# A change to a kernel

A Trainium2 kernel in raw Bass for eight cores. Each change is traced through the code before it is run; then its result is given, and at the end why.

## The inputs

From the reference program:

~~~python
kernel_name = 'mk_sandwich_d1_jaxref_r8_15f12c'
~~~

The reference program's inputs, by name, type and shape, before any split over the cores:

~~~text
L0_attn_x: float32 [4, 1024, 128]
L0_attn_Wqkv_w: float32 [384, 128]
L0_attn_Wqkv_b: float32 [384]
L0_attn_gn_w: float32 [128]
L0_attn_gn_b: float32 [128]
L0_attn_out_w: float32 [128, 128]
L0_attn_out_b: float32 [128]
L0_ffn_Wqkv: float32 [6, 128, 3072]
L0_ffn_q_scale: float32 [6, 64]
L0_ffn_k_scale: float32 [6, 64]
L0_ffn_Wo: float32 [6, 1024, 128]
L0_ffn_ln_g: float32 [6, 128]
L0_ffn_ln_b: float32 [6, 128]
L0_ffn_W1: float32 [6, 128, 682]
L0_ffn_b1: float32 [6, 682]
L0_ffn_W2: float32 [6, 341, 128]
L0_ffn_b2: float32 [6, 128]
~~~

## The kernel

This version passes the check below. Parts that the changes do not touch are left out, as marked.

~~~python
from contextlib import ExitStack
import numpy as np
import concourse.bass as bass
# ... lines 4 to 9 stand in the diff
B, S, D = 4, 1024, 128
P = 128
DEPTH = 6
HEADS, DH, WIN = 16, 64, 32
INNER = HEADS * DH
HALF = DH // 2
HID = int(D * 4 * 2 / 3)
HCH = [(c, min(128, HID - c)) for c in range(0, HID, 128)]
# ... lines 18 to 24 stand in the diff
L = TILES * P
HALO = DEPTH * (WIN + 2)
TAIL = L - HALO
# ... lines 28 to 31 left out
QUADS = 4
QH = HEADS // QUADS
QC = QH * DH
UL = TILES * QUADS
UNITS = DEPTH * UL
WINDOWS = P // WIN
GK = 2 * WIN
VC = 2 * (DH + 1)
# ... lines 40 to 46 stand in the diff
FT = max(len(c) for c in CHUNKS) * P
FTT = FT // P
def chunk_slot(f):
    l, c = divmod(f, NCH)
# ... lines 51 to 57 left out
def kernel_program(nc, x, wkv_t, bkv, wq_t, bq, gn_w, gn_b, wo_t, bo,
                   Wqkv, q_scale, k_scale, Wo, ln_g, ln_b, W1, b1, W2, b2,
                   rotary, band, ident_dram, block_in, seam_in, v_dram, out):
    with ExitStack() as ctx:
        def sb(name, shape, dtype=F32):
            return ctx.enter_context(nc.sbuf_tensor(name, shape, dtype))
        def sem(name):
            return ctx.enter_context(nc.semaphore(name))
        def sems(names):
            return [sem(name) for name in names.split()]
        def psum(name, banks):
            return ctx.enter_context(nc.psum_tensor(name, [P, banks * 512], F32))
        low = [psum(f"bank{i}", 1)[:] for i in range(3)]
        pair = psum("bank3_4", 2)
        high = [psum(f"bank{i}", 1)[:] for i in range(5, 8)]
# ... lines 73 to 82 stand in the diff
        resid = sb("resid", [P, ALL_TILES, D])
        ident = sb("ident", [P, P])
        block = sb("block", [P, 2, P])
        half_neg = sb("half_neg", [P, 2 * QH])
        seam = sb("seam", [P, 1])
# ... lines 88 to 91 left out
        bo_sb = sb("bo_sb", [P, D])
# ... lines 93 to 104 left out
        ln_mv = sb("ln_mv", [P, ALL_TILES, 2])
        ln_var = sb("ln_var", [P, ALL_TILES])
        ln_rs = sb("ln_rs", [P, ALL_TILES])
# ... lines 108 to 127 stand in the diff
        rot = rot_memory[:].rearrange("p (r c h d) -> p r c h d", r=ROT_RING, c=2, h=2 * QH)
        q_sb = sb("q_sb", [P, Q_RING, 2, P])
        k_sb = sb("k_sb", [P, QUADS, 2, WIN + L])
        zeros = sb("zeros", [WIN, VC])
        raw = sb("raw", [P, RAW_RING, 2, 2, DH + 1])
# ... lines 133 to 139 stand in the diff
        oT = sb("oT", [P, O_RING, 2 * P])
        fstat = sb("fstat", [P, FTT, 6])
        fmv = sb("fmv", [P, FTT, 2])
        fvar = sb("fvar", [P, FTT])
# ... lines 144 to 165 stand in the diff
        (a_mean_ps, a_mean, a_sq, a_var_ps, a_var, a_rs, a_scale, a_shift, a_gn) = sems(
            "a_mean_ps a_mean a_sq a_var_ps a_var a_rs a_scale a_shift a_gn")
        a_out_ps, a_out, a_ln2, a_x1, a_xn2, a_xn2T_ps, a_x = sems("a_out_ps a_out a_ln2 a_x1 a_xn2 a_xn2T_ps a_x")
        proj_done, v_done, qkT_done, s_done, pT_done, o_done, oT_done, y_done = sems(
# ... lines 170 to 198 stand in the diff
        def unit(n, lag):
            return n - lag if 0 <= n - lag < UNITS else None
        def parts(u):
            return u // UL, u % UL // QUADS, u % QUADS
        def through(n, lag):
            return min(max(n - lag + 1, 0), UNITS)
        def chunk(n, lag):
            return CHUNK_AT.get(n - lag)
        def result(n, stage):
            return next((c for c, slot in enumerate(RESULT_SLOTS[stage]) if slot == n), None)
        def f_ps(f):
            return F_PS if f < DEPTH * NCH - 1 else SO_PS
        def chunk_columns(f):
            tiles = CHUNKS[f % NCH]
            return tiles[0] * P, len(tiles)
# ... lines 214 to 216 left out
        LOCAL = [range(0, 1), range(1, TILES)]
        blk = ctx.enter_context(nc.Block())
        @blk.sync
        def _(sp):
            def row(v, n):
                return v.rearrange("(a n) -> a n", a=1).broadcast_to([P, n])
            def col(v):
                return v.rearrange("(n a) -> n a", a=1)
# ... lines 225 to 228 left out
            sp.dma_start(ident[:], ident_dram).then_inc(ident_in, 16)
            load_x(1)
            for dst, src in ((wkv_sb[:], wkv_t), (wq_sb[:], wq_t), (bkv_sb[:], row(bkv, 2 * D)), (cols[:, 0:1], col(bq))):
# ... lines 232 to 271 stand in the diff
                sp.wait_ge(v_kept, u + 1)
                sp.dma_start(v_dram[j, :, WIN + t * P:WIN + (t + 1) * P, :].rearrange("g n c -> n g c"),
                             raw[:, u % RAW_RING].rearrange("p g c d -> p g (c d)")).then_inc(done, 16)
            def lay_values(u):
                t, j = u % UL // QUADS, u % QUADS
                done, _ = laid(u)
                sp.wait_ge(*stored(u))
                wait(sp, o_done, u - V_RING + 1)
                for g in range(2):
                    keys = bass.AP(tensor=v_dram.tensor, offset=(2 * j + g) * (WIN + L) * VC + t * P * VC,
# ... lines 282 to 311 left out
        def _(dve):
            def ln_stats(tile, call, halves, arrived=None):
# ... lines 314 to 325 left out
                for h, half in enumerate(halves):
                    dve.wait_ge(ln_mv_done, first + h + 1)
                    dve.tensor_scalar(ln_var[:, half[0]:half[-1] + 1], ln_mv[:, half[0]:half[-1] + 1, 1], EPS, None,
                                      ALU.add).then_inc(ln_var_done, 1)
            def ln_scale(dst, tile, call, halves, done):
                for h, half in enumerate(halves):
                    dve.wait_ge(ln_rs_done, LN_CALLS[call] + h + 1)
                    for i in half:
                        last = dve.tensor_scalar(dst(i), tile(i), ln_mv[:, i, 0:1], ln_rs[:, i:i + 1],
                                                 ALU.subtract, ALU.mult)
                    last.then_inc(done, 1)
# ... lines 337 to 357 stand in the diff
            for i in range(ALL_TILES // 2):
# ... lines 359 to 372 stand in the diff
                make_table(0, t)
            dve.wait_ge(a_var_ps, 1)
            dve.tensor_scalar(gstat[:, 1:2], bank[7][:, 0:1], EPS, None, ALU.add).then_inc(a_var, 1)
            dve.wait_ge(a_rs, 1)
            dve.tensor_tensor(gstat[:, 3:4], gstat[:, 2:3], cols[:, 1:2], ALU.mult).then_inc(a_scale, 1)
            dve.wait_ge(a_scale, 1)
            dve.scalar_tensor_tensor(out=gstat[:, 4:5], in0=gstat[:, 3:4], scalar=gstat[:, 0:1],
                                     in1=cols[:, 2:3], op0=ALU.mult, op1=ALU.add).then_inc(a_shift, 1)
# ... lines 381 to 388 left out
            def out_residual(h):
                here = slice(LOCAL[h][0], LOCAL[h][-1] + 1)
# ... lines 391 to 403 left out
            def window(g, step):
                l, t = divmod(g, TILES)
                side = g % 2
                columns = X[:, WIN + t * P:WIN + (t + 1) * P]
                if step == 0:
                    if l == 0:
                        dve.wait_ge(a_x, 1 if t == 0 else 2)
# ... lines 411 to 417 stand in the diff
                    dve.tensor_tensor(xw[:, side, 1], columns, xw[:, side, 0], ALU.subtract).then_inc(xw_ready, 1)
            dve.wait_ge(a_x, 1)
            clear_seam()
# ... lines 421 to 465 left out
            def result_sum(c):
                ln_scale(tile_of(scaled), result_tile(c), ("final", c), [CHUNKS[c]], z_ln)
                here = slice(CHUNKS[c][0], CHUNKS[c][-1] + 1)
                dve.wait_ge(z_ln, c + 1)
                dve.tensor_tensor(result_sb[:, here, :], scaled[:, here, :], resid[:, here, :], ALU.add).then_inc(z_out, 1)
            def write_y(u):
                g = u // QUADS
                c = g % TILES * P
                dve.wait_ge(y_done, g + 1)
                dve.tensor_tensor(Y[0:64, c:c + P], Y_PS[0:64, 0:P], X[0:64, WIN + c:WIN + c + P], ALU.add)
# ... lines 476 to 501 stand in the diff
                tab = tables[:, l % 2, t]
                heads = QK_PS.rearrange("p (s h d) -> p s h d", s=2, h=QH)
                cos_sin = rot[:, r].rearrange("p c (s h) d -> p c s h d", s=2)
                dve.wait_ge(square_done, u + 1)
# ... lines 506 to 516 stand in the diff
                dve.tensor_tensor(heads[:, 0], heads[:, 0],
                                  tab[:, 0, 0, None, :].broadcast_to([P, QH, DH]), ALU.mult).then_inc(qcos_done, 1)
                dve.wait_ge(qcos_done, u + 1)
                dve.tensor_tensor(cos_sin[:, 0, 0], heads[:, 0], cos_sin[:, 1, 0], ALU.add).then_inc(qsum_done, 1)
            def sum_squares(u):
                dve.wait_ge(square_done, u + 1)
                dve.tensor_reduce(sumsq[:, u % ROT_RING, 0, :], square[:], AX.X, ALU.add).then_inc(ssq_done, 1)
                dve.wait_ge(ssq_done, u + 1)
                dve.tensor_scalar(sumsq[:, u % ROT_RING, 1, :], sumsq[:, u % ROT_RING, 0, :], 1e-24, None,
                                  ALU.max).then_inc(floor_done, 1)
            for n in range(SLOTS):
                l_now, _, j_now = parts(n)
                if n < len(steps := (out_stats, out_residual, layers_input)):
# ... lines 530 to 535 stand in the diff
                    write_y(u)
                if (f := chunk(n, 1)) is not None:
                    stats(f)
# ... lines 539 to 552 left out
                if next_window:
                    window(n // QUADS + 1, 0)
                if (u := unit(n, 0)) is not None:
                    rotate(u)
                if next_window:
# ... lines 558 to 568 stand in the diff
                    normalize(f)
# ... lines 570 to 579 stand in the diff
                        for j, s in pieces(n, ROUND_SLOTS):
                            round_weights(l_now + 1, j, s)
                if (c := result(n, "stats")) is not None and c > 0:
# ... lines 583 to 585 left out
        def _(pool):
            def ln_pow(call, halves):
                for h, half in enumerate(halves):
                    here = slice(half[0], half[-1] + 1)
                    pool.wait_ge(ln_var_done, LN_CALLS[call] + h + 1)
# ... lines 591 to 598 stand in the diff
            pool.memset(k_sb[:, :, :, 0:WIN], 0.0).then_inc(memory_set, 1)
            pool.memset(zeros[:], 0.0).then_inc(memory_set, 1)
            pool.memset(raw[:, :, :, :, DH:DH + 1], 1.0).then_inc(memory_set, 1)
# ... lines 602 to 616 stand in the diff
                    ln_pow((calls[n], 1), LOCAL[1:2])
                if (f := chunk(n, 1)) is not None:
                    tiles = chunk_columns(f)[1]
                    pool.wait_ge(eps_done, f + 1)
                    pool.tensor_tensor(frs[:, 0:tiles], fvar[:, 0:tiles], half_neg[:, 0:tiles],
                                       ALU.pow).then_inc(frs_done, 1)
                if (u := unit(n, K_LAG)) is not None:
                    r = u % ROT_RING
                    k_cos, k_sin = (rot[:, r, part, QH:2 * QH, :] for part in range(2))
# ... lines 626 to 638 stand in the diff
                if (u := unit(n, YW_LAG)) is not None and u % UL == QUADS - 1:
                    pool.wait_ge(y_written, u // QUADS + 1)
                    column = Y[:, SEAM:SEAM + 1]
                    pool.tensor_tensor(column, column, seam[:], ALU.mult).then_inc(y_seam, 1)
# ... lines 643 to 645 left out
        def _(act):
# ... lines 647 to 662 left out
            for h in range(2):
                act.activation(xnT[:, 512 * h:512 * h + 512], ctxT[:, 512 * h:512 * h + 512], ACT.Square,
                               bias=gstat[:, 0:1], accum_out=cssq[:, h:h + 1]).then_inc(a_sq, 1)
            act.wait_ge(a_shift, 1)
            for half in LOCAL:
                here = slice(half[0] * P, (half[-1] + 1) * P)
                act.activation(qT[:, here], ctxT[:, here], ACT.Identity,
                               scale=gstat[:, 3:4], bias=gstat[:, 4:5]).then_inc(a_gn, 1)
            def keep_input(h):
                half, w = LOCAL[h], len(LOCAL[h]) * P
                act.wait_ge(a_xn2T_ps, h + 1)
                for side in range(2):
                    rows = slice(64 * side, 64 * side + 64)
                    c = WIN + half[0] * P + side
# ... lines 677 to 690 stand in the diff
                src = f_ps(f)[0][0:cn, k * FT:k * FT + w] if k < 2 else f_ps(f)[0][0:cn, 0:w]
                act.activation(gate[0:cn, k, 0:w], src, ACT.Gelu,
                               bias=fcols[0:cn, l % 2, 3 + CH + k:4 + CH + k]).then_inc(gelu_done, 1)
            def keep_v(u):
                act.wait_ge(v_done, u + 1)
                if u >= RAW_RING:
                    act.wait_ge(*stored(u - RAW_RING))
# ... lines 698 to 705 left out
            def keep_qk(u):
# ... lines 707 to 709 left out
                act.activation(q_sb[:, u % Q_RING], qkT[:, 0:2], ACT.Copy)
                act.activation(k_sb[:, j, :, WIN + t * P:WIN + (t + 1) * P], qkT[:, 2:4], ACT.Copy).then_inc(qk_kept, 1)
            def take_squares(u):
                act.wait_ge(proj_done, u + 1)
# ... lines 714 to 726 stand in the diff
                act.wait_ge(x_ready, (DEPTH - 1) * NCH + c + 1)
                wait(act, z_ps, c - 1)
                for side in range(2):
                    rows = slice(64 * side, 64 * side + 64)
# ... lines 731 to 733 left out
            for n in range(SLOTS):
                if n == 3:
                    keep_input(1)
                if (f := chunk(n, 3)) is not None:
                    gelu(f, 0)
                    gelu(f, 1)
# ... lines 740 to 752 stand in the diff
                    gelu(f, 2)
                if (u := unit(n, EXP_LAG)) is not None:
                    exponentials(u)
                if (u := unit(n, V_LAG)) is not None:
# ... lines 757 to 762 left out
        def _(pe):
# ... lines 764 to 797 left out
            for sums, ready, done in ((csum, a_ctx, a_mean_ps), (cssq, a_sq, a_var_ps)):
# ... lines 799 to 803 left out
                last.then_inc(done, 1)
            for h, half in enumerate(LOCAL):
                pe.wait_ge(a_gn, h + 1)
                for i in half:
                    last = pe.matmul(bank[4 + h][:, (i - half[0]) * D:(i - half[0] + 1) * D], qT[:, i * P:i * P + P],
# ... lines 809 to 818 stand in the diff
                c, tiles = chunk_columns(f)
                l = f // NCH
                pe.wait_ge(y_written, l * TILES + CHUNKS[f % NCH][-1] + 1)
                pe.wait_ge(y_seam, l + 1)
                if f < DEPTH * NCH - 1:
                    wait(pe, hid_done, f * CH)
# ... lines 825 to 828 left out
                last.then_inc(ft_done, 1)
            def to_features(f):
                pe.wait_ge(fnorm_done, f + 1)
                wait(pe, x_ready, f)
                for i in range(chunk_columns(f)[1]):
                    last = pe.transpose(f_ps(f)[1][:, i * P:(i + 1) * P], fnorm[:, i, :], ident[:])
                last.then_inc(fback_done, 1)
# ... lines 836 to 848 stand in the diff
                        last = part(side_ps[:, k * FT:k * FT + n], first + c0, cn)
                    last.then_inc(up_done, 1)
                    return
                pe.wait_ge(gelu_done, f * CH + 2)
                c0, cn = HCH[2]
                part(f_ps(f)[0][:, 0:n], HID + c0, cn)
                part(f_ps(f)[0][:, FT:FT + n], c0, cn).then_inc(up_done, 1)
            def down(f):
                l, n = f // NCH, chunk_columns(f)[1] * P
                pe.wait_ge(hid_done, (f + 1) * CH)
                for k, (c0, cn) in enumerate(HCH):
                    last = pe.matmul(f_ps(f)[1][:, 0:n], w2[0:cn, l % 2, k, :], hidden[0:cn, k, 0:n],
                                     start=(k == 0), stop=(k == CH - 1))
                last.then_inc(down_done, 1)
            def project(u):
                l, t, j = parts(u)
# ... lines 865 to 878 stand in the diff
                wait(pe, pT_kept, u)
                for c in range(2):
                    last = pe.transpose(PT_PS[:, c * P:(c + 1) * P],
# ... lines 882 to 889 stand in the diff
                    last = pe.transpose(QT_PS[:, c * P:c * P + P],
# ... lines 891 to 897 stand in the diff
                pe.wait_ge(qk_kept, u + 1)
                for c in range(2):
                    for w in range(WINDOWS):
# ... lines 901 to 909 stand in the diff
                pe.wait_ge(*laid(u))
                for c in range(2):
                    for w in range(WINDOWS):
                        for g in range(2):
                            rows = slice(GK * g, GK * (g + 1))
# ... lines 915 to 927 left out
            def add_to_y(u):
                l, t, j = parts(u)
                pe.wait_ge(o_kept, u + 1)
                if j == 0:
                    pe.wait_ge(attn_in[l % 2], (l // 2 + 1) * NATTN * 16)
                    wait(pe, y_written, u // QUADS)
                for c in range(2):
                    last = pe.matmul(Y_PS, wo[:, l % 2, 2 * j + c, :], oT[:, u % O_RING, c * P:c * P + P],
# ... lines 936 to 941 stand in the diff
                if (f := chunk(n, 3)) is not None:
                    up(f, 1)
                if (f := chunk(n, 4)) is not None:
# ... lines 945 to 980 left out
def rotary_tables(half):
# ... lines 982 to 984 left out
    freqs = (t[:, None] * inv_freq[None, :]).astype(np.float64)
    base = ((angles + np.float32(0.4 * DH)) / np.float32(1.4 * DH)).astype(np.float64)
    power = ((t - S // 2) / (WIN // 2)).astype(np.float64)
    scale = base[None, :] ** power[:, None]
# ... lines 989 to 1004 stand in the diff
    a = {k: np.ascontiguousarray(v) for k, v in inputs.items()}
    w = a["L0_attn_Wqkv_w"]
    group = np.arange(P) // A_HEAD
# ... lines 1008 to 1032 left out
    v_dram = nc.dram_tensor("v_by_token", (QUADS, 2, WIN + L, VC), F32, kind="Internal").ap()
# ... lines 1034 to 1037 left out
~~~

## The check

Each version is built for the chip and then run in the instruction-level simulator with its race detector on. The run must end, and the outputs must be finite and agree with the reference within bounds. A version can fail by a data race, a semaphore race, a deadlock, NaN or inf, wrong values, a read of memory that it has not written, or a refusal by the build. The simulator fills memory that was never written with NaN and refuses most reads of bytes that still belong to an earlier tile.

## Change 1, to the kernel above

~~~diff
--- before.py
+++ after.py
@@ -4,6 +4,7 @@
 from concourse import mybir
 F32 = mybir.dt.float32
 F32R = mybir.dt.float32r
+BF16 = mybir.dt.bfloat16
 ALU = mybir.AluOpType
 ACT = mybir.ActivationFunctionType
 AX = mybir.AxisListType
@@ -18,7 +19,7 @@
 CH = len(HCH)
 A_HEAD = 4
 EPS = 1e-5
-MASKED = -1e30
+MASKED = -2.0 ** 100
 CORES = 8
 HALVES = CORES // B
 TILES = 5
@@ -40,7 +41,7 @@
 WINDOW_SLOTS = (3, 2, 3, 2, 2)
 K_LAG, V_LAG, QT_LAG, S_LAG, MAX_LAG, EXP_LAG, PT_LAG, O_LAG, NORM_LAG, OT_LAG, Y_LAG, YW_LAG = (
     1, 1, 2, 3, 4, 4, 5, 5, 6, 6, 7, 8)
-RAW_RING, V_RING, ROT_RING, NORM_RING, Q_RING, SCORE_RING, PROB_RING, PT_RING, O_RING = 3, 4, 3, 5, 2, 2, 2, 2, 2
+RAW_RING, V_RING, ROT_RING, NORM_RING, Q_RING, SCORE_RING, PROB_RING, PT_RING, O_RING = 3, 4, 3, 2, 2, 2, 2, 2, 2
 STORE_TURNS = 2
 CHUNKS = [range(0, 2), range(2, 4), range(4, 5)]
 NCH = len(CHUNKS)
@@ -73,10 +74,10 @@
         bank = low + [pair[:, 0:512], pair[:, 512:1024]] + high
         QK_PS, VP_PS, QT_PS, SO_PS, Y_PS, F_PS = bank[0], bank[1], bank[2], bank[3:5], bank[5][:, 0:P], bank[6:8]
         PT_PS, OT_PS = VP_PS[:, QC:2 * QC], QT_PS[:, 0:2 * P]
-        O_AT, MAX_AT = 2 * GK, 2 * GK + VC + 2
+        O_AT = 2 * GK
         both = pair[:].rearrange("p (g n) -> p g n", g=2)
+        score_ps = both[:, :, 0:2 * GK].rearrange("p g (c k) -> p g c k", c=2)
         out_ps = both[:, :, O_AT:O_AT + VC].rearrange("p g (c d) -> p g c d", c=2)
-        rowmax = pair[:, MAX_AT:MAX_AT + QH]
         END_PS = (QK_PS, VP_PS, QT_PS)
         X = sb("X", [P, WIN + L + 1])
         Y = sb("Y", [P, L + 1])
@@ -108,20 +109,21 @@
         csum = sb("csum", [P, 2])
         cssq = sb("cssq", [P, 2])
         gstat = sb("gstat", [P, 5])
-        wqkv = sb("wqkv", [P, QUADS, 3, QC])
-        wqkv_hi = sb("wqkv_hi", [P, 2, QUADS, 3, QC], F32R)
-        wqkv_lo = sb("wqkv_lo", [P, 2, QUADS, 3, QC], F32R)
+        wqk = sb("wqk", [P, QUADS, 2, QC])
+        wqk_hi = sb("wqk_hi", [P, 2, QUADS, 2, QC], F32R)
+        wqk_lo = sb("wqk_lo", [P, 2, QUADS, 2, QC], F32R)
+        wv = sb("wv", [P, 2, QUADS, QC])
         wo = sb("wo", [P, 2, INNER // P, D])
-        scales = sb("scales", [P, 2, 2, DH])
+        scales = sb("scales", [P, 2, 2, 2, DH])
         tables = sb("tables", [P, 2, TILES, 2, 2, DH])
         rotary_sb = sb("rotary_sb", [P, TILES, 2, 2, DH])
-        w1 = sb("w1", [P, 2 * HID])
-        w1_hi = sb("w1_hi", [P, 2, 2 * HID], F32R)
-        w1_lo = sb("w1_lo", [P, 2, 2 * HID], F32R)
+        w1 = sb("w1", [P, 2, 2 * HID])
         w2 = sb("w2", [P, 2, CH, D])
         fcols = sb("fcols", [P, 2, 3 + 2 * CH])
         xw = sb("xw", [P, 2, 2, P], F32R)
-        masks = sb("masks", [P, TILES, GK])
+        band_sb = sb("band_sb", [P, TILES, WINDOWS, GK])
+        masks = sb("masks", [P, TILES, WINDOWS, GK], BF16)
+        one_hot = sb("one_hot", [P, WIN], BF16)
         square = sb("square", [P, 2 * QH, DH])
         sumsq = sb("sumsq", [P, ROT_RING, 2, 2 * QH])
         rnorm = sb("rnorm", [P, NORM_RING, 2 * QH])
@@ -133,7 +135,7 @@
         vs = vs_memory[:].rearrange("p (r w c d) -> p r w c d", r=V_RING, w=WINDOWS, c=2)
         scores = sb("scores", [P, SCORE_RING, QH, GK])
         probs = sb("probs", [P, PROB_RING, QH, GK])
-        nbias = sb("nbias", [P, SCORE_RING, QH])
+        rowmax = sb("rowmax", [P, SCORE_RING, 2, 2])
         rsum = sb("rsum", [P, O_RING, 2, 2])
         pT = sb("pT", [P, PT_RING, 2, P])
         o_sb = sb("o_sb", [P, O_RING, 2, 2, DH])
@@ -144,22 +146,22 @@
         frs = sb("frs", [P, FTT])
         fnorm = sb("fnorm", [P, FTT, P])
         fxn = sb("fxn", [P, FT])
-        fxn_hi = sb("fxn_hi", [P, FT], F32R)
-        fxn_lo = sb("fxn_lo", [P, FT], F32R)
         gate = sb("gate", [P, CH, FT])
         hidden = sb("hidden", [P, CH, FT])
         straight = xnT[:, 0:2 * FT].rearrange("p (a n) -> p a n", a=2)
         result_sb = xn[:, 0:TILES, :]
-        ident_in, kv_in, consts_in, memory_set, out_stored, ffn_in = sems(
-            "ident_in kv_in consts_in memory_set out_stored ffn_in")
+        ident_in, kv_in, consts_in, memory_set, out_stored = sems(
+            "ident_in kv_in consts_in memory_set out_stored")
+        ffn_in = sems("ffn_in_even ffn_in_odd")
         x_in = sems("x_in_first x_in_second")
-        wqkv_in = [sem(f"wqkv_in_quad{j}") for j in range(QUADS)]
+        wqk_in = [sem(f"wqk_in_quad{j}") for j in range(QUADS)]
+        wv_in = sems("wv_in_even wv_in_odd")
         attn_in = sems("attn_in_even attn_in_odd")
-        zeros_stored = sem("zeros_stored")
+        zeros_stored, masks_set = sems("zeros_stored masks_set")
         v_stored = [sem(f"v_stored_turn{i}") for i in range(STORE_TURNS)]
         v_laid = [sem(f"v_laid_slot{i}") for i in range(V_RING)]
-        tables_set, w_high, w_split, xw_high, xw_ready, w1_high, w1_split = sems(
-            "tables_set w_high w_split xw_high xw_ready w1_high w1_split")
+        tables_set, w_high, w_split, xw_high, xw_ready = sems(
+            "tables_set w_high w_split xw_high xw_ready")
         ln_parts_done, ln_mv_done, ln_var_done, ln_rs_done = sems("ln_parts_done ln_mv_done ln_var_done ln_rs_done")
         (a_xn, a_xnT_ps, a_xnT, a_kv_ps, a_kv, a_state_ps, a_state, a_q_ps, a_q, a_ctx_ps, a_ctx) = sems(
             "a_xn a_xnT_ps a_xnT a_kv_ps a_kv a_state_ps a_state a_q_ps a_q a_ctx_ps a_ctx")
@@ -170,29 +172,28 @@
             "proj_done v_done qkT_done s_done pT_done o_done oT_done y_done")
         square_done, v_kept, qk_kept, exp_done, o_kept, pT_kept = sems(
             "square_done v_kept qk_kept exp_done o_kept pT_kept")
-        sin_done, rot_done, qcos_done, qsum_done, ssq_done, max_done, nbias_done, rsum_done, norm_done, y_written = sems(
-            "sin_done rot_done qcos_done qsum_done ssq_done max_done nbias_done rsum_done norm_done y_written")
-        floor_done, rnorm_done, ksum_done, kscale_done = sems("floor_done rnorm_done ksum_done kscale_done")
+        sin_done, rot_done, qcos_done, qsum_done, ssq_done, max_done, shift_done, rsum_done, norm_done, y_written = sems(
+            "sin_done rot_done qcos_done qsum_done ssq_done max_done shift_done rsum_done norm_done y_written")
+        floor_done, rnorm_done, ksum_done, scaled_done = sems("floor_done rnorm_done ksum_done scaled_done")
         y_seam, x_seam, x_ready = sems("y_seam x_seam x_ready")
-        ft_done, fstat_done, faggr_done, eps_done, frs_done, fnorm_done, fback_done, fhigh_done, fsplit_done = sems(
-            "ft_done fstat_done faggr_done eps_done frs_done fnorm_done fback_done fhigh_done fsplit_done")
+        ft_done, fstat_done, faggr_done, eps_done, frs_done, fnorm_done, fback_done, fscale_done = sems(
+            "ft_done fstat_done faggr_done eps_done frs_done fnorm_done fback_done fscale_done")
         up_done, gelu_done, hid_done, down_done = sems("up_done gelu_done hid_done down_done")
         z_straight, z_ps, z_ln, z_out = sems("z_straight z_ps z_ln z_out")
         def stored(u):
             return v_stored[u % STORE_TURNS], (u // STORE_TURNS + 1) * 16
         def laid(u):
             return v_laid[u % V_RING], (u // V_RING + 1) * 2 * 16
-        NKV, NCONST, NATTN, NFFN = 4, 8, 3, 6 + 2 * CH
+        NKV, NCONST, NATTN, NFFN = 4, 8, 7, 6 + 2 * CH
         NSET = 5
         WARM_UP = 10
         ATTENTION_AT, FEED_FORWARD_AT, QUADS_AT = 6, 15, 17
-        PIECES = QUADS * 3
-        ROUND_SLOTS = (2, 2, 5, 6, 9, 9, 12, 13, 14, 14, 17, 17)
-        SPLIT_SLOTS = (6, 6, 6, 6, 10, 10, 14, 15, 18, 18, 18, 18)
-        W1_SLOTS = (2, 6)
+        PIECES = QUADS * 2
+        ROUND_SLOTS = (2, 5, 6, 9, 12, 13, 14, 17)
+        SPLIT_SLOTS = (6, 6, 6, 10, 14, 15, 18, 18)
         TABLE_SLOTS = (10, 12, 13, 14, 17)
         def pieces(n, slots):
-            return [divmod(i, 3) for i, slot in enumerate(slots) if slot == n % UL]
+            return [divmod(i, 2) for i, slot in enumerate(slots) if slot == n % UL]
         def wait(eng, semaphore, count):
             if count > 0:
                 eng.wait_ge(semaphore, count)
@@ -232,40 +233,46 @@
                 sp.dma_start(dst, src).then_inc(kv_in, 16)
             for dst, src in (
                 (block[:], block_in), (cols[:, 1:2], col(gn_w)), (cols[:, 2:3], col(gn_b)), (wout_sb[:], wo_t),
-                (bo_sb[:], row(bo, D)), (rotary_sb[:], rotary), (masks[:], band), (seam[:], seam_in),
+                (bo_sb[:], row(bo, D)), (rotary_sb[:], rotary), (band_sb[:], band), (seam[:], seam_in),
             ):
                 sp.dma_start(dst, src).then_inc(consts_in, 16)
             def load_quads(l):
                 for j in range(QUADS):
                     if l > 0:
-                        sp.wait_ge(w_split, (l - 1) * PIECES + (j + 1) * 3)
-                    sp.dma_start(wqkv[:, j], Wqkv[l].rearrange(
-                        "p (s j n) -> p j s n", s=3, j=QUADS)[:, j]).then_inc(wqkv_in[j], 16)
+                        sp.wait_ge(w_split, (l - 1) * PIECES + (j + 1) * 2)
+                    sp.dma_start(wqk[:, j], Wqkv[l].rearrange(
+                        "p (s j n) -> p j s n", s=3, j=QUADS)[:, j, 0:2]).then_inc(wqk_in[j], 16)
+                wait(sp, v_done, (l - 1) * UL)
+                sp.dma_start(wv[:, l % 2], Wqkv[l].rearrange(
+                    "p (s j n) -> p s j n", s=3, j=QUADS)[:, 2]).then_inc(wv_in[l % 2], 16)
             def load_attention(l):
                 wait(sp, y_done, (l - 1) * TILES)
                 wait(sp, tables_set, (l - 1) * TILES)
                 for dst, src in (
                     (wo[:, l % 2], Wo[l].rearrange("(c p) n -> p c n", p=P)),
-                    (scales[:, l % 2, 0, :], row(q_scale[l], DH)),
-                    (scales[:, l % 2, 1, :], row(k_scale[l], DH)),
+                    (scales[:, l % 2, 0, 0, :], row(q_scale[l], DH)),
+                    (scales[:, l % 2, 1, 0, :], row(k_scale[l], DH)),
+                    (scales[:, l % 2, 0, 1, 0:HALF], row(q_scale[l, HALF:DH], HALF)),
+                    (scales[:, l % 2, 0, 1, HALF:DH], row(q_scale[l, 0:HALF], HALF)),
+                    (scales[:, l % 2, 1, 1, 0:HALF], row(k_scale[l, HALF:DH], HALF)),
+                    (scales[:, l % 2, 1, 1, HALF:DH], row(k_scale[l, 0:HALF], HALF)),
                 ):
                     sp.dma_start(dst, src).then_inc(attn_in[l % 2], 16)
             def load_feed_forward(l):
-                wait(sp, w1_split, l)
                 wait(sp, x_ready, (l - 1) * NCH)
                 for dst, src in (
-                    (w1[:], W1[l]),
+                    (w1[:, l % 2], W1[l]),
                     (w2[:, l % 2, 0:CH - 1, :], W2[l, 0:(CH - 1) * P, :].rearrange("(c p) n -> p c n", p=P)),
                     (w2[0:HCH[-1][1], l % 2, CH - 1, :], W2[l, (CH - 1) * P:HID, :]),
                     (fcols[:, l % 2, 0:1], col(ln_g[l])), (fcols[:, l % 2, 1:2], col(ln_b[l])),
                     (fcols[:, l % 2, 2:3], col(b2[l])),
                 ):
-                    sp.dma_start(dst, src).then_inc(ffn_in, 16)
+                    sp.dma_start(dst, src).then_inc(ffn_in[l % 2], 16)
                 for side in range(2):
                     for c, (c0, cn) in enumerate(HCH):
                         k = 3 + side * CH + c
                         sp.dma_start(fcols[0:cn, l % 2, k:k + 1],
-                                     col(b1[l, side * HID + c0:side * HID + c0 + cn])).then_inc(ffn_in, 16)
+                                     col(b1[l, side * HID + c0:side * HID + c0 + cn])).then_inc(ffn_in[l % 2], 16)
             def store_values(u):
                 t, j = u % UL // QUADS, u % QUADS
                 done, _ = stored(u)
@@ -337,21 +344,12 @@
             def tile_of(buffer):
                 return lambda i: buffer[:, i, :]
             def round_weights(l, j, s):
-                dve.wait_ge(wqkv_in[j], (l + 1) * 16)
-                wait(dve, v_done, (l - 1) * UL)
-                dve.tensor_copy(wqkv_hi[:, l % 2, j, s], wqkv[:, j, s]).then_inc(w_high, 1)
-            def round_w1(l):
-                dve.wait_ge(ffn_in, (l + 1) * NFFN * 16)
-                wait(dve, up_done, (l - 1) * NCH * CH)
-                dve.tensor_copy(w1_hi[:, l % 2], w1[:]).then_inc(w1_high, 1)
-            def split_w1(l):
-                dve.wait_ge(w1_high, l + 1)
-                dve.tensor_tensor(w1_lo[:, l % 2], w1[:], w1_hi[:, l % 2], ALU.subtract).then_inc(w1_split, 1)
+                dve.wait_ge(wqk_in[j], (l + 1) * 16)
+                wait(dve, proj_done, (l - 1) * UL)
+                dve.tensor_copy(wqk_hi[:, l % 2, j, s], wqk[:, j, s]).then_inc(w_high, 1)
             def make_table(l, t):
                 dve.wait_ge(attn_in[l % 2], (l // 2 + 1) * NATTN * 16)
-                dve.tensor_tensor(tables[:, l % 2, t], rotary_sb[:, t],
-                                  scales[:, l % 2, :, None, :].broadcast_to([P, 2, 2, DH]),
-                                  ALU.mult).then_inc(tables_set, 1)
+                dve.tensor_tensor(tables[:, l % 2, t], rotary_sb[:, t], scales[:, l % 2], ALU.mult).then_inc(tables_set, 1)
             ln_stats(tile_of(resid), "x", WHOLE, x_in)
             ln_scale(tile_of(xn), tile_of(resid), "x", WHOLE, a_xn)
             dve.wait_ge(kv_in, NKV * 16)
@@ -359,14 +357,20 @@
                 dve.wait_ge(a_kv_ps, i + 1)
                 dve.tensor_tensor(kv[:, 2 * i:2 * i + 2, :], bank[2 + i][:].rearrange("p (t n) -> p t n", t=2),
                                   bkv_sb[:, None, :].broadcast_to([P, 2, 2 * D]), ALU.add).then_inc(a_kv, 1)
-            for s in range(3):
+            for s in range(2):
                 round_weights(0, 0, s)
             dve.wait_ge(consts_in, NCONST * 16)
+            dve.wait_ge(ident_in, 16)
             dve.wait_ge(a_state_ps, 1)
             dve.tensor_tensor(state[:], bank[6][:, 0:P], block[:, 0, :], ALU.mult).then_inc(a_state, 1)
             for j in range(1, QUADS):
-                for s in range(3):
+                for s in range(2):
                     round_weights(0, j, s)
+            dve.tensor_copy(masks[:], band_sb[:])
+            for g in range(2):
+                rows = slice(GK * g, GK * (g + 1))
+                last = dve.tensor_copy(one_hot[rows], ident[rows, GK * g:GK * g + WIN])
+            last.then_inc(masks_set, 1)
             dve.wait_ge(a_mean_ps, 1)
             dve.tensor_scalar(gstat[:, 0:1], bank[7][:, 0:1], -1.0, None, ALU.mult).then_inc(a_mean, 1)
             for t in range(TILES):
@@ -411,7 +415,7 @@
                     else:
                         dve.wait_ge(x_ready, (l - 1) * NCH + chunk_of_tile(t) + 1)
                     dve.wait_ge(x_seam, l + 1)
-                    wait(dve, v_done, (g - 1) * QUADS)
+                    wait(dve, proj_done, (g - 1) * QUADS)
                     dve.tensor_copy(xw[:, side, 0], columns).then_inc(xw_high, 1)
                 else:
                     dve.wait_ge(xw_high, g + 1)
@@ -476,26 +480,28 @@
                 dve.tensor_tensor(Y[64:128, c + 1:c + 1 + P], Y_PS[64:128, 0:P],
                                   X[64:128, WIN + c + 1:WIN + c + 1 + P], ALU.add).then_inc(y_written, 1)
             def find_max(u):
-                t, r = u % UL // QUADS, u % SCORE_RING
                 dve.wait_ge(s_done, u + 1)
                 wait(dve, o_done, through(u + S_LAG, O_LAG))
+                dve.tensor_reduce(rowmax[:, u % SCORE_RING], score_ps, AX.X, ALU.max).then_inc(max_done, 1)
+            def subtract_max(u):
+                r = u % SCORE_RING
                 wait(dve, exp_done, u - SCORE_RING + 1)
-                for h in range(QH):
-                    last = dve.tensor_tensor_reduce(
-                        scores[:, r, h, :], SO_PS[h % 2][:, (h // 2) * GK:(h // 2 + 1) * GK], masks[:, t, :],
-                        1.0, -3e38, ALU.add, ALU.max, rowmax[:, h:h + 1])
-                last.then_inc(max_done, 1)
                 dve.wait_ge(max_done, u + 1)
-                dve.scalar_tensor_tensor(out=nbias[:, r], in0=rowmax, scalar=-1.0, in1=rnorm[:, u % NORM_RING, 0:QH],
-                                         op0=ALU.mult, op1=ALU.mult).then_inc(nbias_done, 1)
+                dve.tensor_tensor(scores[:, r].rearrange("p (c g) k -> p g c k", c=2), score_ps,
+                                  rowmax[:, r, :, :, None].broadcast_to([P, 2, 2, GK]),
+                                  ALU.subtract).then_inc(shift_done, 1)
+            def invert_sums(u):
+                dve.wait_ge(o_done, u + 1)
+                wait(dve, norm_done, u - O_RING + 1)
+                dve.reciprocal(rsum[:, u % O_RING], out_ps[:, :, :, DH]).then_inc(rsum_done, 1)
             def normalize_out(u):
                 r = u % O_RING
-                dve.wait_ge(o_done, u + 1)
-                dve.reciprocal(rsum[:, r], out_ps[:, :, :, DH]).then_inc(rsum_done, 1)
                 wait(dve, oT_done, u - O_RING + 1)
                 dve.wait_ge(rsum_done, u + 1)
                 dve.tensor_tensor(o_sb[:, r].rearrange("p c g d -> p g c d"), out_ps[:, :, :, 0:DH],
                                   rsum[:, r, :, :, None].broadcast_to([P, 2, 2, DH]), ALU.mult).then_inc(norm_done, 1)
+            def halves(heads):
+                return heads.rearrange("p s h (a d) -> p s h a d", a=2)
             def rotate(u):
                 l, t, j = parts(u)
                 r = u % ROT_RING
@@ -506,11 +512,8 @@
                 if t == 0:
                     dve.wait_ge(tables_set, (l + 1) * TILES)
                 wait(dve, qkT_done, u - ROT_RING + 1)
-                for a in range(2):
-                    here, there = slice(a * HALF, (a + 1) * HALF), slice((1 - a) * HALF, (2 - a) * HALF)
-                    last = dve.tensor_tensor(cos_sin[:, 1, :, :, there], heads[:, :, :, here],
-                                             tab[:, :, 1, None, here].broadcast_to([P, 2, QH, HALF]), ALU.mult)
-                last.then_inc(sin_done, 1)
+                dve.tensor_tensor(halves(cos_sin[:, 1]), halves(heads)[:, :, :, ::-1],
+                                  halves(tab[:, :, 1, None, :].broadcast_to([P, 2, QH, DH])), ALU.mult).then_inc(sin_done, 1)
                 dve.tensor_tensor(cos_sin[:, 0, 1], heads[:, 1],
                                   tab[:, 1, 0, None, :].broadcast_to([P, QH, DH]), ALU.mult).then_inc(rot_done, 1)
                 dve.wait_ge(sin_done, u + 1)
@@ -530,6 +533,10 @@
                     steps[n](1)
                 if (u := unit(n, MAX_LAG)) is not None:
                     find_max(u)
+                if (u := unit(n, NORM_LAG)) is not None:
+                    invert_sums(u)
+                if (u := unit(n, MAX_LAG)) is not None:
+                    subtract_max(u)
                 if (u := unit(n, NORM_LAG)) is not None:
                     normalize_out(u)
                 if (u := unit(n, YW_LAG)) is not None and u % QUADS == QUADS - 1 and u < UNITS - 1:
@@ -558,11 +565,6 @@
                     window(n // QUADS + 1, 1)
                 if (u := unit(n, 0)) is not None:
                     sum_squares(u)
-                if (f := chunk(n, 2)) is not None:
-                    w = chunk_columns(f)[1] * P
-                    dve.wait_ge(fhigh_done, f + 1)
-                    dve.tensor_tensor(fxn_lo[:, 0:w], fxn[:, 0:w], fxn_hi[:, 0:w],
-                                      ALU.subtract).then_inc(fsplit_done, 1)
                 if n == RESULT_SLOTS["sum"][0]:
                     result_sum(0)
                 if (f := chunk(n, 1)) is not None:
@@ -570,10 +572,6 @@
                 if (f := chunk(n, 3)) is not None:
                     gated(f, 2)
                 if n < UNITS:
-                    if n % UL == W1_SLOTS[0]:
-                        round_w1(l_now)
-                    if n % UL == W1_SLOTS[1]:
-                        split_w1(l_now)
                     if l_now + 1 < DEPTH:
                         if n % UL in TABLE_SLOTS:
                             make_table(l_now + 1, TABLE_SLOTS.index(n % UL))
@@ -591,8 +589,8 @@
                     pool.tensor_tensor(ln_rs[:, here], ln_var[:, here], half_neg[:, 0:len(half)],
                                        ALU.pow).then_inc(ln_rs_done, 1)
             def split_weights(l, j, s):
-                pool.wait_ge(w_high, l * PIECES + j * 3 + s + 1)
-                pool.tensor_tensor(wqkv_lo[:, l % 2, j, s], wqkv[:, j, s], wqkv_hi[:, l % 2, j, s],
+                pool.wait_ge(w_high, l * PIECES + j * 2 + s + 1)
+                pool.tensor_tensor(wqk_lo[:, l % 2, j, s], wqk[:, j, s], wqk_hi[:, l % 2, j, s],
                                    ALU.subtract).then_inc(w_split, 1)
             pool.memset(half_neg[:], -0.5).then_inc(memory_set, 1)
             pool.memset(X[:, 0:WIN + 1], 0.0).then_inc(memory_set, 1)
@@ -602,15 +600,15 @@
             pool.wait_ge(memory_set, NSET)
             ln_pow("x", WHOLE)
             for j in range(2):
-                for s in range(3):
+                for s in range(2):
                     split_weights(0, j, s)
             pool.wait_ge(a_var, 1)
             pool.tensor_tensor(gstat[:, 2:3], gstat[:, 1:2], half_neg[:, 0:1], ALU.pow).then_inc(a_rs, 1)
-            for s in range(3):
+            for s in range(2):
                 split_weights(0, 2, s)
             ln_pow(("out", 0), LOCAL[0:1])
             ln_pow(("x1", 0), LOCAL[0:1])
-            for s in range(3):
+            for s in range(2):
                 split_weights(0, 3, s)
             for n in range(SLOTS):
                 if n < len(calls := ("out", "x1")):
@@ -626,13 +624,15 @@
                     pool.wait_ge(rot_done, u + 1)
                     pool.tensor_tensor(k_cos, k_cos, k_sin, ALU.add).then_inc(ksum_done, 1)
                     pool.wait_ge(floor_done, u + 1)
-                    wait(pool, exp_done, u - NORM_RING + 1)
+                    wait(pool, scaled_done, u - NORM_RING + 1)
                     pool.tensor_tensor(rnorm[:, u % NORM_RING, :], sumsq[:, r, 1, :], half_neg[:, 0:2 * QH],
                                        ALU.pow).then_inc(rnorm_done, 1)
                     pool.wait_ge(rnorm_done, u + 1)
                     pool.wait_ge(ksum_done, u + 1)
-                    pool.tensor_tensor(k_cos, k_cos, rnorm[:, u % NORM_RING, QH:2 * QH, None].broadcast_to([P, QH, DH]),
-                                       ALU.mult).then_inc(kscale_done, 1)
+                    pool.wait_ge(qsum_done, u + 1)
+                    pool.tensor_tensor(rot[:, r, 0], rot[:, r, 0],
+                                       rnorm[:, u % NORM_RING, :, None].broadcast_to([P, 2 * QH, DH]),
+                                       ALU.mult).then_inc(scaled_done, 1)
                 if n < UNITS - UL:
                     for j, s in pieces(n, SPLIT_SLOTS):
                         split_weights(n // UL + 1, j, s)
@@ -677,14 +677,12 @@
                     last = act.activation(X[rows, c:c + w], F_PS[h][rows, 0:w], ACT.Copy)
                 last.then_inc(a_x, 1)
             keep_input(0)
-            def scale_normal(f, dst):
+            def scale_normal(f):
                 l, w = f // NCH, chunk_columns(f)[1] * P
-                act.wait_ge(ffn_in, (l + 1) * NFFN * 16)
+                act.wait_ge(ffn_in[l % 2], (l // 2 + 1) * NFFN * 16)
                 act.wait_ge(fback_done, f + 1)
-                done = act.activation(dst[:, 0:w], f_ps(f)[1][:, 0:w], ACT.Identity, scale=fcols[:, l % 2, 0:1],
-                                      bias=fcols[:, l % 2, 1:2])
-                if dst is fxn:
-                    done.then_inc(fhigh_done, 1)
+                act.activation(fxn[:, 0:w], f_ps(f)[1][:, 0:w], ACT.Identity, scale=fcols[:, l % 2, 0:1],
+                               bias=fcols[:, l % 2, 1:2]).then_inc(fscale_done, 1)
             def gelu(f, k):
                 l, (c0, cn), w = f // NCH, HCH[k], chunk_columns(f)[1] * P
                 act.wait_ge(up_done, f * CH + (1 if k < 2 else CH))
@@ -714,13 +712,9 @@
                 wait(act, ssq_done, u)
                 act.activation(square[:].rearrange("p h d -> p (h d)"), QK_PS, ACT.Square).then_inc(square_done, 1)
             def exponentials(u):
-                act.wait_ge(nbias_done, u + 1)
+                act.wait_ge(shift_done, u + 1)
                 wait(act, pT_done, u - PROB_RING + 1)
-                for h in range(QH):
-                    last = act.activation(probs[:, u % PROB_RING, h, :], scores[:, u % SCORE_RING, h, :], ACT.Exp,
-                                          bias=nbias[:, u % SCORE_RING, h:h + 1],
-                                          scale=rnorm[:, u % NORM_RING, h:h + 1])
-                last.then_inc(exp_done, 1)
+                act.activation(probs[:, u % PROB_RING], scores[:, u % SCORE_RING], ACT.Exp).then_inc(exp_done, 1)
             def straighten(c):
                 c0, tiles = chunk_columns(c)
                 w = tiles * P
@@ -740,13 +734,11 @@
                 if (u := unit(n, 0)) is not None:
                     take_squares(u)
                 if n < UNITS and (f := chunk(n, 2)) is not None:
-                    scale_normal(f, fxn_hi)
+                    scale_normal(f)
                 if (u := unit(n, PT_LAG)) is not None:
                     keep_pT(u)
-                if (f := chunk(n, 2)) is not None:
-                    if n >= UNITS:
-                        scale_normal(f, fxn_hi)
-                    scale_normal(f, fxn)
+                if n >= UNITS and (f := chunk(n, 2)) is not None:
+                    scale_normal(f)
                 if (u := unit(n, QT_LAG)) is not None:
                     keep_qk(u)
                 if (f := chunk(n, 3)) is not None:
@@ -809,10 +801,9 @@
                                      wout_sb[:], start=True, stop=True)
                 last.then_inc(a_out_ps, 1)
             transposes(xn, 0, LOCAL[0], F_PS[0], a_xn2, a_xn2T_ps)
-            def split_product(dst, g, l, j, columns):
-                for i, (part, w) in enumerate(((0, wqkv_hi), (0, wqkv_lo), (1, wqkv_hi))):
-                    last = pe.matmul(dst, xw[:, g % 2, part, :],
-                                     w[:, l % 2, j, columns].rearrange("p a n -> p (a n)"),
+            def split_product(dst, g, l, j):
+                for i, (part, w) in enumerate(((0, wqk_hi), (0, wqk_lo), (1, wqk_hi))):
+                    last = pe.matmul(dst, xw[:, g % 2, part, :], w[:, l % 2, j].rearrange("p a n -> p (a n)"),
                                      start=(i == 0), stop=(i == 2))
                 return last
             def to_tokens(f):
@@ -836,13 +827,10 @@
             def up(f, step):
                 l, n = f // NCH, chunk_columns(f)[1] * P
                 def part(dst, c, cn):
-                    for i, (w, side) in enumerate(((w1_hi, fxn_hi), (w1_lo, fxn_hi), (w1_hi, fxn_lo))):
-                        last = pe.matmul(dst[0:cn], w[:, l % 2, c:c + cn], side[:, 0:n], start=(i == 0), stop=(i == 2))
-                    return last
+                    return pe.matmul(dst[0:cn], w1[:, l % 2, c:c + cn], fxn[:, 0:n], start=True, stop=True)
                 if step < 2:
                     if step == 0:
-                        pe.wait_ge(fsplit_done, f + 1)
-                        pe.wait_ge(w1_split, l + 1)
+                        pe.wait_ge(fscale_done, f + 1)
                     side_ps, first = ((f_ps(f)[0], HID), (f_ps(f)[1], 0))[step]
                     for k in range(2):
                         c0, cn = HCH[k]
@@ -865,14 +853,17 @@
                 if j == 0:
                     pe.wait_ge(xw_ready, u // QUADS + 1)
                 if t == 0:
-                    pe.wait_ge(w_split, l * PIECES + (j + 1) * 3)
+                    pe.wait_ge(w_split, l * PIECES + (j + 1) * 2)
                 wait(pe, qsum_done, u)
-                split_product(QK_PS, u // QUADS, l, j, slice(0, 2)).then_inc(proj_done, 1)
+                split_product(QK_PS, u // QUADS, l, j).then_inc(proj_done, 1)
             def project_v(u, n):
                 l, t, j = parts(u)
                 wait(pe, pT_kept, through(n, PT_LAG))
                 wait(pe, v_kept, u)
-                split_product(VP_PS[:, 0:QC], u // QUADS, l, j, slice(2, 3)).then_inc(v_done, 1)
+                if t == 0 and j == 0:
+                    pe.wait_ge(wv_in[l % 2], (l // 2 + 1) * 16)
+                pe.matmul(VP_PS[:, 0:QC], X[:, WIN + t * P:WIN + (t + 1) * P], wv[:, l % 2, j],
+                          start=True, stop=True).then_inc(v_done, 1)
             def transpose_probs(u, n):
                 pe.wait_ge(exp_done, u + 1)
                 wait(pe, v_kept, through(n - 1, V_LAG))
@@ -882,8 +873,7 @@
                                         probs[:, u % PROB_RING, 2 * c:2 * c + 2].rearrange("p h k -> p (h k)"), ident[:])
                 last.then_inc(pT_done, 1)
             def transpose_qk(u, n):
-                pe.wait_ge(kscale_done, u + 1)
-                pe.wait_ge(qsum_done, u + 1)
+                pe.wait_ge(scaled_done, u + 1)
                 wait(pe, qk_kept, u)
                 wait(pe, o_kept, through(n - 1, OT_LAG))
                 for c in range(4):
@@ -891,7 +881,7 @@
                                         rot[:, u % ROT_RING, 0, 2 * c:2 * c + 2].rearrange("p h d -> p (h d)"), ident[:])
                 last.then_inc(qkT_done, 1)
             def free_scores(n):
-                wait(pe, nbias_done, through(n - 1, S_LAG))
+                wait(pe, shift_done, through(n - 1, S_LAG))
                 wait(pe, norm_done, through(n - 1, O_LAG))
             def score(u):
                 l, t, j = parts(u)
@@ -901,9 +891,10 @@
                         for g in range(2):
                             rows = slice(GK * g, GK * (g + 1))
                             keys = t * P + w * WIN
-                            last = pe.matmul(SO_PS[g][w * WIN:(w + 1) * WIN, c * GK:(c + 1) * GK],
-                                             q_sb[rows, u % Q_RING, c, w * WIN:(w + 1) * WIN],
-                                             k_sb[rows, j, c, keys:keys + GK], start=True, stop=True)
+                            block_ps = SO_PS[g][w * WIN:(w + 1) * WIN, c * GK:(c + 1) * GK]
+                            pe.matmul(block_ps, one_hot[rows], masks[rows, t, w], start=True, stop=False)
+                            last = pe.matmul(block_ps, q_sb[rows, u % Q_RING, c, w * WIN:(w + 1) * WIN],
+                                             k_sb[rows, j, c, keys:keys + GK], start=False, stop=True)
                 last.then_inc(s_done, 1)
             def attend(u):
                 pe.wait_ge(pT_kept, u + 1)
@@ -936,6 +927,7 @@
                                      start=(j == 0 and c == 0), stop=(j == QUADS - 1 and c == 1))
                 if j == QUADS - 1:
                     last.then_inc(y_done, 1)
+            pe.wait_ge(masks_set, 1)
             for n in range(SLOTS):
                 if (u := unit(n, 0)) is not None:
                     project(u)
@@ -989,16 +981,19 @@
     tab = np.zeros((L, 2, 2, DH), np.float64)
     for side, s in enumerate((scale * 8.0, 1.0 / scale)):
         tab[:, side, 0, :HALF] = tab[:, side, 0, HALF:] = np.cos(freqs) * s
-        tab[:, side, 1, :HALF] = np.sin(freqs) * s
-        tab[:, side, 1, HALF:] = -np.sin(freqs) * s
+        tab[:, side, 1, :HALF] = -np.sin(freqs) * s
+        tab[:, side, 1, HALF:] = np.sin(freqs) * s
     return np.ascontiguousarray(tab.reshape(TILES, P, 2, 2, DH).transpose(1, 0, 2, 3, 4)).astype(np.float32)
 def band_masks(half):
-    q = np.arange(P)[:, None, None] + P * np.arange(TILES)[None, :, None]
-    k = (np.arange(P) // WIN * WIN)[:, None, None] + P * np.arange(TILES)[None, :, None] + np.arange(GK) - WIN
+    block = WIN * np.arange(TILES * WINDOWS)[None, :, None]
+    q = block + np.arange(WIN)[:, None, None]
+    k = block - WIN + np.arange(GK)
     seen = (k <= q) & (k >= q - WIN) & (k >= 0)
     if half == 0:
         seen &= (k >= SEAM) | (q < SEAM)
-    return np.where(seen, np.float32(0), np.float32(MASKED)).astype(np.float32)
+    rows = np.zeros((2, GK, TILES, WINDOWS, GK), np.float32)
+    rows[:, 0:WIN] = np.where(seen, np.float32(0), np.float32(MASKED)).reshape(WIN, TILES, WINDOWS, GK)
+    return rows.reshape(P, TILES, WINDOWS, GK)
 def kernel(**inputs):
     import concourse.bacc as bacc
     from concourse.bass_utils import run_bass_kernel_spmd
~~~

### Trace

1. Hunks in order:
- BF16 is added, `MASKED` becomes -2^100, `NORM_RING` goes from 5 to 2.
- PSUM: the `rowmax` columns go; `score_ps` views banks 3 and 4.
- SBUF: `wqk`, `wqk_hi`, `wqk_lo` and `wv` replace the three-part weights. `w1` becomes parity-buffered fp32, `scales` grows, and `band_sb`, bf16 `masks`, `one_hot` and `rowmax` appear.
- Semaphores: `ffn_in` is split by parity; `wv_in`, `masks_set`, `shift_done`, `scaled_done` and `fscale_done` are new.
- SP: the `wv` load waits on `v_done`; four half-swapped scale loads are added.
- DVE: mask copies, `find_max`/`subtract_max`, `invert_sums`, and one reversed-half product in `rotate`.
- Pool: one scaling of q and k together.
- ACT: one `Exp` and one `scale_normal`.
- PE: plain fp32 for v and `up`, and a mask matmul ahead of each score matmul.
- Host: sine signs and mask layout.

2. Space. Attention weights took 12288 + 2·24576 = 61440 bytes per partition and now take 8192 + 2·16384 + 8192 = 49152. `w1` falls from 13640 to 5456, and `fxn_hi`/`fxn_lo` free 2048. The additions are 5120 (`band_sb`), 1280 for the larger masks, and 1024 (`scales`). The total shrinks.

3. Masks: who writes them before the first score? DVE waits `consts_in` at 8·16 and `ident_in` at 16, copies `masks`, then both halves of `one_hot`; the last copy increments `masks_set`, and PE waits for 1 before its loop. For g=1 the rows are 64..127 and the identity columns 64..95, so row 64+i has its one at column i for i<32. Rows 32..63 of each mask half are zero. -2^100 is exact in bf16.

4. Does the extra start clear another group? For each (c, w, g), `start=True` is followed directly by the `start=False, stop=True` partner on the same columns and quadrant. The Trainium skill's PSUM page says a first matmul clears bits over the bank and written quadrants, not data. c=0 is complete before c=1 starts, and `out_ps` data survives. Row tile g=0 goes to bank 3 and g=1 to bank 4, so two row tiles do not share a bank. Both matmuls of a pair have K=64, M=32, N=64.

5. Banks 3 and 4 between PE and DVE. At slot 20 DVE runs `find_max(16)`, which waits `s_done` 17 and `o_done` through(19,5)=15, so `attend(14)` has ended. `invert_sums(14)`, `subtract_max(16)` and `normalize_out(14)` follow. PE at slot 20 passes `free_scores` only with `shift_done` 17 and `norm_done` 15. That covers every DVE read. For u=0, `find_max` waits `o_done` through(3,5)=0, and no attention output exists yet. In the tail `through` caps at UNITS.

6. Rings in that path. `rowmax[u%2]` is rewritten after `s_done` u+1, which itself needed `shift_done` of u-1. `scores` waits `exp_done` u-1. `rsum` waits `norm_done` u-1, set in the preceding slot. Head order: h=2c+g on both sides of `subtract_max`, with shapes [P,2,2,64]. Only the first input is PSUM; `rowmax` is now SBUF.

7. Normalisation. Previously exp used q's inverse norm as a scale. Now Pool multiplies all eight q and k heads after `rnorm_done`, `ksum_done` and `qsum_done`, each at u+1. `transpose_qk` waits `scaled_done`, so dropping its direct `qsum_done` wait leaves the chain closed. With ring 2, Pool waits `scaled_done` u-1 before rewriting `rnorm`; its only reader is that scaling. Exp arguments are at most 0, and every query sees its own key.

8. `rotate`: output half a receives input half 1-a times table half a. Host signs are now -sin for the first half and +sin for the second, and scale halves are swapped by the new DMAs, equal to the old products. Operand legality: merging adjacent dimensions separately, the PSUM source is (8, -32 step 2, 32), the table (2, zero-step 4, 64) and the destination contiguous. Each fits three free dimensions. The old table operand also needed three. Whether the builder merges each operand alone and accepts `::-1` is not printed. That leaves a small open risk.

9. Counts. Attention loads are 1+2+4 = 7 = `NATTN`. `PIECES` is 8, with eight entries in both slot tuples. For layer 2, `ffn_in[0]` must reach 2·12·16; SP issues that load after `x_ready` 3, so layer 0's buffers are free. `up` relies on `fscale_done`, whose ACT producer waited `ffn_in`.

10. Moved reads. `project_v` reads X directly. PE had passed `xw_ready` for that tile in `project`, and DVE's window waited `x_ready` and `x_seam` first. The next write of X follows `down_done`, later on PE than those matmuls; the TensorE page states matmuls complete in program order. `xw` and the hi/lo weights now have only `project` as reader on PE, so `proj_done` is the proper reuse count: (g-1)·4 and (l-1)·20.

11. Can the SP wait on `v_done` close a cycle? `round_weights` for layer l runs from slot 2 of layer l-1, so the quads for l must have been issued before it. With `QUADS_AT` = 17, this points to slot 17 of layer l-2, though that call is left out. For l=2 SP needs `v_done` 20, thus `project_v(19)` at PE slot 20. That needs `v_kept` 19, and `keep_v(18)` needs stored(15), which SP has issued by about slot 16 or 17. `attend(14)`, at slot 19, needs laid(14); `attend(15)` may stand ahead of `project_v(19)` and need laid(15). The old last split at slot 18 already let SP stall there, but the new wait reaches two slots further. The slack hangs on unseen SP and PE lines; no printed line proves a cycle.

12. `wv` parity: layer 2's load waits `v_done` 20, after which layer 0 is unread. `wv_in[0]` at 32 for layer 2 can come only from that second DMA. Its source view takes the third part, [P,4,256], matching the destination.

13. Weighing. No printed access is unordered and no value changes beyond rounding. The riskiest new access is the shared score/output banks, closed by `shift_done` and `norm_done` in `free_scores`. The remaining exposures are SP blocking on `v_done` near slot 17 and the reversed access pattern. The forecast is a pass, with a hang as the next most likely result.

Verdict before the run: it passes the check (chance of passing: 68 in 100).

### Result

The version passed the check.

## Why change 1 passed

A near version failed with a semaphore race:

~~~text
SemaphoreRace: Activation (I-6391) waits for semaphore $105 ffn_in >= 192, which can be met by SP (I-81) (incremented it to 48), SP (I-82) (incremented it to 64), SP (I-83) (incremented it to 80), SP (I-84) (incremented it to 96), SP (I-85) (incremented it to 112), SP (I-86) (incremented it to 128), SP (I-87) (incremented it to 144), SP (I-88) (incremented it to 160), SP (I-89) (incremented it to 176), SP (I-90) (incremented it to 192) and also by SP (I-83) (incremented it to 80), SP (I-84) (incremented it to 96), SP (I-85) (incremented it to 112), SP (I-86) (incremented it to 128), SP (I-87) (incremented it to 144), SP (I-88) (incremented it to 160), SP (I-89) (incremented it to 176), SP (I [cut]
~~~

From that version to this one:

~~~diff
--- before.py
+++ after.py
@@ -151,6 +151,7 @@
         straight = xnT[:, 0:2 * FT].rearrange("p (a n) -> p a n", a=2)
         result_sb = xn[:, 0:TILES, :]
-        ident_in, kv_in, consts_in, memory_set, out_stored, ffn_in = sems(
-            "ident_in kv_in consts_in memory_set out_stored ffn_in")
+        ident_in, kv_in, consts_in, memory_set, out_stored = sems(
+            "ident_in kv_in consts_in memory_set out_stored")
+        ffn_in = sems("ffn_in_even ffn_in_odd")
         x_in = sems("x_in_first x_in_second")
         wqk_in = [sem(f"wqk_in_quad{j}") for j in range(QUADS)]
@@ -267,10 +268,10 @@
                     (fcols[:, l % 2, 2:3], col(b2[l])),
                 ):
-                    sp.dma_start(dst, src).then_inc(ffn_in, 16)
+                    sp.dma_start(dst, src).then_inc(ffn_in[l % 2], 16)
                 for side in range(2):
                     for c, (c0, cn) in enumerate(HCH):
                         k = 3 + side * CH + c
                         sp.dma_start(fcols[0:cn, l % 2, k:k + 1],
-                                     col(b1[l, side * HID + c0:side * HID + c0 + cn])).then_inc(ffn_in, 16)
+                                     col(b1[l, side * HID + c0:side * HID + c0 + cn])).then_inc(ffn_in[l % 2], 16)
             def store_values(u):
                 t, j = u % UL // QUADS, u % QUADS
@@ -679,5 +680,5 @@
             def scale_normal(f):
                 l, w = f // NCH, chunk_columns(f)[1] * P
-                act.wait_ge(ffn_in, (l + 1) * NFFN * 16)
+                act.wait_ge(ffn_in[l % 2], (l // 2 + 1) * NFFN * 16)
                 act.wait_ge(fback_done, f + 1)
                 act.activation(fxn[:, 0:w], f_ps(f)[1][:, 0:w], ACT.Identity, scale=fcols[:, l % 2, 0:1],
~~~

The easiest place to break was the feed-forward load. The old `load_feed_forward(l)` began with `wait(sp, w1_split, l)`. `split_w1(0)` follows `round_w1(0)`, which waited for `ffn_in` at 192, so layer 1's loads were issued after layer 0's twelve had landed. The change buffers `w1` by parity and drops that wait. What remains, `wait(sp, x_ready, (l - 1) * NCH)`, has count 0 at l = 1, so layers 0 and 1 can be in flight together.

On one `ffn_in`, layer 0's wait for 12·16 = 192 could then be filled partly by layer 1's DMAs. The near version's message says this of the Activation wait `>= 192`: one set of SP increments runs from I-81, and another starts at I-83. The first set ends at I-90 with 192, the last of layer 0's twelve. The end of the second set is cut, but it leaves out I-81 and I-82, so to reach 192 it needs later increments of `ffn_in`, which are layer 1's loads.

`ffn_in[l % 2]` with `(l // 2 + 1) * NFFN * 16` separates them. Layer 2, the next user of the even semaphore, waits for `x_ready` 3. That follows layer 0's chunks, whose `scale_normal` had waited for 192. The deciding rule comes from the message: different increments must not be able to meet one wait. The Trainium skill's DMA page gives the same hazard on the chip for two DMAs sharing a semaphore.

The trace in hindsight. The forecast was right. Step 9 came nearest: it counted 2·12·16 = 384 for layer 2 and the `x_ready` 3 gate, but used the gate only for buffers. It never asked what layers 0 and 1 would do on one counter once `wait(sp, w1_split, l)` was gone.

Step 6 is false in "set in the preceding slot": `norm_done` u-1 is set by `normalize_out(u-2)`, two slots before `invert_sums(u)`. Its conclusion stands. Step 2's list of additions leaves out `one_hot`, 64 bytes per partition; the total still shrinks.

Step 10's claim on the next write of X and step 11's slot for the quad loads rest on left-out lines. The result settles, for the build and simulator, step 8's doubt on `::-1` and step 11's on a hang. Chip behaviour: not run.

To carry over. When a buffer is doubled and the wait that spaced its DMA loads is removed, check whether two loads in flight can now fill one semaphore's count, including the first layers, where the remaining wait has count 0.
